# A change to a kernel

A Trainium2 kernel in raw Bass. Each change is traced through the code before it is run; then its result is given, and at the end why.

## The inputs

From the reference program:

~~~python
kernel_name = 'mk_flamingo_gated_d1_seqx_r4_4439c9'
~~~

The reference program's inputs, by name, type and shape:

~~~text
x: float32 [4, 512, 512]
ctx_2048: float32 [4, 512, 512]
g_xattn: float32 [1]
g_ffn: float32 [1]
L0_ffn_Wa: float32 [512, 1536]
L0_ffn_Wp: float32 [512, 512]
L0_ffn_w_std: float32 [16]
L0_ffn_w_rec: float32 [16]
~~~

## The kernel

This version passes the check below. Parts that the changes do not touch are left out, as marked.

~~~python
import concourse.bass as bass
from concourse import mybir
from concourse.alu_op_type import AluOpType as ALU
from contextlib import ExitStack
FP32 = mybir.dt.float32
FP32R = mybir.dt.float32r
BF16 = mybir.dt.bfloat16
U16 = mybir.dt.uint16
U32 = mybir.dt.uint32
ACT = mybir.ActivationFunctionType
AX = mybir.AxisListType
B, T, C = 4, 512, 512
H, D, R = 16, 32, 8
DS = D - R
P = 128
PV_ROWS = 64 + D + 1
NT = T // P
NK = C // P
NF = 3 * C
STEPS = H // 2
SLOTS = 4
SCALE = float(D) ** -0.5
FP8_MAX, ACT_EPS, W_EPS, LN_EPS = 448.0, 1e-4, 1e-6, 1e-5
MAGIC, MIN_NORMAL, EXPONENT_BITS = 1.5 * 2.0 ** 20, 2.0 ** -6, 0x7F80
MAX_UNITS = [[(3, 0)], [(2, 0), (0, 384)], [(1, 0)]]
EXP_UNITS = [[(0, 0)], [(1, 0), (3, 384)], [(2, 0)]]
PROB_COL = [0, 512, 1024, 896]
UNIT_COL = [0, 512, 1024]
UNIT_LEN = [512, 512, 256]
FILL = [
    ["Q2", "K2", "", ""],
    ["Q3", "W0", "", "W1"],
    ["K3", "W2", "", "W3"],
    ["X0", "X1", "", "S0"],
    ["X2 S1", "X3", "", "S2"],
    ["H0 S3", "H1", "", "H2"],
    ["H3", "q0", "", "k0"],
    ["q1", "k1", "", ""],
]
DOWN = {(1, 0): [0], (1, 2): [1], (2, 0): [2], (2, 2): [3], (2, 3): [4], (3, 0): [5], (3, 3): [6], (4, 0): [7]}
DVE_CHAIN, POOL_CHAIN = 43, 11
def pieces(gap, more):
    for name in gap.split():
        if more or name[0] in "VQK":
            yield name[0], int(name[1])
class Chain:
    def __init__(self, eng, sem):
        self.eng, self.sem, self.base, self.n = eng, sem, 0, 0
    def __call__(self, ins, wait=lambda eng, sem, count: eng.wait_ge(sem, count)):
        self.n += 1
        ins.then_inc(self.sem, 1)
        wait(self.eng, self.sem, self.base + self.n)
    def at(self, base):
        self.base, self.n = base, 0
def flamingo_block(nc, x, ctx, g_xattn, g_ffn, wa, wp, w_std, w_rec, out):
    es = ExitStack()
    with es:
        def sb(name, shape, dt=FP32):
            return es.enter_context(nc.sbuf_tensor(name, shape, dt))
        def pb(name, dt=FP32):
            return es.enter_context(nc.psum_tensor(name, [P, 512], dt))
        def sem(name):
            return es.enter_context(nc.semaphore(name))
# ... lines 64 to 79 left out
        def magic(n, k):
            if isinstance(n, int):
                place = (values if k < NT else x_all[:, 1, 2, :])[:, 256 * (k % 2):256 * (k % 2) + 256]
            else:
                place = y[:, k % 2, 256:512]
            return place.bitcast(BF16)
        ident = sb("ident", [P, P])
        ident_bf = sb("ident_bf", [P, P], BF16)
        future = sb("future", [P, P], BF16)
# ... lines 89 to 91 left out
        neg_half = sb("neg_half", [P, NT])
        spare = x_all[:, 1, 0, :]
        swap = spare[:, 256:256 + H * R].bitcast(U32).rearrange("p (h e) -> p h e", h=H)
        half = spare[:, 384:384 + 2 * H].rearrange("p (q h) -> p q h", q=2)
        tails = [x_all[:, 1, 1 + 2 * (i // 2), 256 * (i % 2):256 * (i % 2) + 2 * H * R]
                 .rearrange("p (q h e) -> p q h e", q=2, h=H) for i in range(NK)]
        late_raw = qk_hi[:].bitcast(FP32).rearrange("p g w t -> p (g w t)")[:, 0:NF]
        raw_w = [work[:, 0:NF], work[:, NF:2 * NF], work[:, 2 * NF:3 * NF], late_raw]
        raw_wp = y[:]
        first_x = qk_lo[:].bitcast(FP32).rearrange("p g w t -> p (g w) t")
        w_amax, w_top = sb("w_amax", [P, NT * NK]), sb("w_top", [P, NT * NK])
        w_up, w_down = sb("w_up", [P, NT * NK]), sb("w_down", [P, NT * NK])
        x_amax = sb("x_amax", [P, NT, NK])
        x_up, x_down = sb("x_up", [P, NT, NK]), sb("x_down", [P, NT, NK])
        bn1, mv1 = sb("bn1", [P, NT, 6]), sb("mv1", [P, NT, 2])
        bn2, mv2 = sb("bn2", [P, NT, 6]), sb("mv2", [P, NT, 2])
        rstd1, rstd2 = sb("rstd1", [P, NT]), sb("rstd2", [P, NT])
        row_max = sb("row_max", [P, 8])
        neg_max = sb("neg_max", [8, P], FP32R)
        rden = sb("rden", [P, 8])
        max_bank = [pb("max_bank0"), pb("max_bank1")]
        exp_bank = [pb("exp_bank0"), pb("exp_bank1")]
        pv_bank = pb("pv_bank")
        turn_bank = pb("turn_bank")
        turned_max = exp_bank[0][0:8, 0:P]
        mm_bank = [pb("mm_bank0"), pb("mm_bank1")]
        y_bank = [exp_bank[0], exp_bank[1], turn_bank, exp_bank[1]]
        s_begun = sem("s_begun")
        s_const = sem("s_const")
        s_cleared = sem("s_cleared")
        s_small = sem("s_small")
        s_tanh = sem("s_tanh")
        s_root = sem("s_root")
        s_wload = [sem(f"s_wload{i}") for i in range(NK + 1)]
        s_wscaled = sem("s_wscaled")
# ... lines 127 to 149 left out
        s_sm, s_max = sem("s_sm"), sem("s_max")
        s_mt, s_neg = sem("s_mt"), sem("s_neg")
        s_st, s_exp = sem("s_st"), sem("s_exp")
        s_causal = sem("s_causal")
        s_pv = sem("s_pv")
        s_pvcopy, s_pvt = sem("s_pvcopy"), sem("s_pvt")
        s_norm = sem("s_norm")
        s_yt, s_yhi, s_ylo = sem("s_yt"), sem("s_yhi"), sem("s_ylo")
        s_wpmm = sem("s_wpmm")
        s_outt = sem("s_outt")
# ... lines 160 to 162 left out
        FIRST_OUT = NT
        def wait_apart(eng, sem, count):
            if not isinstance(count, int):
                count = eng.to_reg(count)
                eng.wait_ge(s_begun, 1)
            eng.wait_ge(sem, count)
        def per_batch(eng, body):
            with eng.Fori(0, B - 1) as b:
                body(b, True)
            body(B - 1, False)
        FIRST_TURNS = [(name[0], int(name[1])) for name in "W0 X0 W1 W2 X1 W3 X2 X3 H0 H1 H2 H3".split()]
        def first_bank(p):
            return (turn_bank, exp_bank[0])[p % 2]
        block = es.enter_context(nc.Block())
        @block.sync
        def _(sp):
# ... lines 179 to 181 left out
            def load_tiles(n, parity):
                for i in range(NT):
                    sp.dma_start(x_all[:, parity, i, :], x_v[n, i, :, :]).then_inc(s_xload[i], 16)
            def load_ctx(n):
                for i in range(NT):
                    if isinstance(n, int):
                        src, dst = ctx_v[n, i, :, :], ctx_raw[:, i, :]
                    else:
                        src, dst = ctx_v[bass.ds(n, 1), i, :, :].rearrange("a p c -> p a c"), ctx_raw[:, i:i + 1, :]
                    sp.dma_start(dst, src).then_inc(s_ctxload[i], 16)
# ... lines 192 to 213 left out
            def body(b, more, ctx_more):
                if more:
                    for i in range(NT):
                        if isinstance(b, int):
                            dst, src = x_all[:, (b + 1) % 2, i, :], x_v[b + 1, i, :, :]
                        else:
                            dst = x_all[:, bass.ds((b + 1) % 2, 1), i, :]
                            src = x_v[bass.ds(b + 1, 1), i, :, :].rearrange("a p c -> p a c")
                        sp.dma_start(dst, src).then_inc(s_xload[i], 16)
                for u in range(SLOTS, STEPS):
                    stack(b, u)
                if ctx_more:
                    wait_apart(sp, s_scaled, 8 * b + 8 + NT)
                    load_ctx(b + 2)
                if more:
                    for u in range(SLOTS):
                        stack(b + 1, u)
                for i in range(NT):
                    wait_apart(sp, s_outt, FIRST_OUT + NT * b + i + 1)
                    if not isinstance(b, int):
                        sp.dma_start(out_v[bass.ds(b, 1), i, :, :].rearrange("a p c -> p a c"),
                                     x_all[:, bass.ds(b % 2, 1), i, :]).then_inc(s_store, 16)
                    else:
                        sp.dma_start(out_v[b, i, :, :], x_all[:, b % 2, i, :]).then_inc(s_store, 16)
                wait_apart(sp, s_store, 16 * NT * b + 16 * NT)
# ... lines 239 to 243 left out
        def _(pool):
            chain = Chain(pool, s_pool)
            pool.memset(neg_half[:], -0.5).then_inc(s_begun, 1)
            chain(pool.memset(ident[:], 0.0))
            chain(pool.affine_select(out=ident[:], in_=ident[:], compare_op=ALU.not_equal, fill=1.0,
                                     base=0, pattern=[[-1, P]], channel_multiplier=1))
            pool.tensor_copy(ident_bf[:], ident[:]).then_inc(s_const, 1)
            chain(pool.memset(future[:], 0.0))
            pool.affine_select(out=future[:], in_=future[:], compare_op=ALU.is_ge, fill=-3.0e38,
                               base=0, pattern=[[-1, P]], channel_multiplier=1).then_inc(s_const, 1)
            pool.wait_ge(s_const, 2)
# ... lines 255 to 257 left out
            chain(pool.memset(half, 0.5))
            def top(n):
                wait_apart(pool, s_amax, n + 1)
                pool.partition_all_reduce(w_top[:], w_amax[:], P, bass.bass_isa.ReduceOp.max).then_inc(s_top, 1)
            def inv_std(n, mv, rstd, lo, hi, var_sem, rstd_sem, count):
                wait_apart(pool, var_sem, count)
                chain(pool.tensor_scalar(rstd[:, lo:hi], mv[:, lo:hi, 1], LN_EPS, None, ALU.add))
                pool.tensor_tensor(rstd[:, lo:hi], rstd[:, lo:hi], neg_half[:, lo:hi], ALU.pow).then_inc(rstd_sem, 1)
            def inv_std1(n):
                inv_std(n, mv1, rstd1, 0, NT, s_var1, s_rstd1, n + 1)
            def inv_std2(n, pair):
                inv_std(n, mv2, rstd2, 2 * pair, 2 * pair + 2, s_x1, s_rstd2, NT * n + 2 * pair + 2)
            def blocks(ap):
                return ap.rearrange("p (k c) -> p k c", k=NK)
            def spread(scales):
                return scales.unsqueeze(2).broadcast_to([P, NK, P])
            def scale_up(n, k):
                buf = tile_buf[:, k % 4, :]
                if k < NT:
# ... lines 277 to 282 left out
                pool.tensor_tensor(blocks(buf), blocks(src), spread(up), ALU.mult).then_inc(s_scaled, 1)
            def quantise(n, k):
                buf = tile_buf[:, k % 4, :]
                pool.wait_ge(s_magic, 8 * n + k + 1)
                chain(pool.tensor_tensor(buf, buf, magic(n, k), ALU.add))
                pool.tensor_tensor(buf, buf, magic(n, k), ALU.subtract).then_inc(s_round, 1)
            def zero_future(b, u, j):
                wait_apart(pool, s_exp, 48 * b + 6 * u + 3 * j + 3)
                three = prob[j].rearrange("p (a c) -> p a c", c=256)[:, 0:5:2, 0:P]
                pool.affine_select(out=three, in_=three, compare_op=ALU.is_ge, fill=0.0,
                                   base=0, pattern=[[0, 3], [1, P]], channel_multiplier=-1)
                fourth = prob[j][:, PROB_COL[3]:PROB_COL[3] + P]
                last = pool.affine_select(out=fourth, in_=fourth, compare_op=ALU.is_ge, fill=0.0,
                                          base=0, pattern=[[1, P]], channel_multiplier=-1)
                if j:
                    last.then_inc(s_causal, 1)
# ... lines 299 to 311 left out
            def first_scale_up(i):
                pool.wait_ge(s_xscale, i - 1)
                buf = blocks(first_x[:, i, :])
                pool.tensor_tensor(buf, buf, spread(x_up[:, i, :]), ALU.mult).then_inc(s_scaled, 1)
            def first_round(i):
                buf = first_x[:, i, :]
                pool.wait_ge(s_magic, NT + i - 1)
                chain(pool.tensor_tensor(buf, buf, magic(0, NT + i), ALU.add))
                pool.tensor_tensor(buf, buf, magic(0, NT + i), ALU.subtract).then_inc(s_round, 1)
            inv_std1(0)
            top(0)
            scale_up(0, 0)
            scale_up(0, 1)
            for k in range(NT):
                quantise(0, k)
                if k + 2 < NT:
                    scale_up(0, k + 2)
            first_scale_up(2)
            first_scale_up(3)
            first_round(2)
            first_round(3)
            pool.wait_ge(s_small, 64)
            chain(pool.tensor_scalar(wsr_root[:], wsr[:], 1e-8, None, ALU.max))
            pool.tensor_tensor(wsr_root[:], wsr_root[:], half, ALU.pow).then_inc(s_root, 1)
            weight_lo(0)
            weight_lo(1)
            inv_std2(0, 0)
            weight_lo(2)
            inv_std2(0, 1)
            weight_lo(3)
            pool.wait_ge(s_whi, NK + 1)
            pool.tensor_tensor(wp_lo[:], raw_wp, wp_hi[:].bitcast(FP32), ALU.subtract).then_inc(s_wlo, 1)
            pool.sem_inc(s_scaled, 2)
            pool.sem_inc(s_round, 2)
            first = chain.n
            def body(b, more):
                n = b + 1
                chain.at(first + POOL_CHAIN * b)
                before = {0: [(top, ()), (scale_up, (0,)), (scale_up, (1,))], 4: [(inv_std2, (0,))], 5: [(inv_std2, (1,))]}
                after = {0: [(quantise, (0,)), (scale_up, (2,)), (quantise, (1,)), (inv_std1, ()), (scale_up, (3,))],
                         1: [(quantise, (2,)), (quantise, (3,)), (scale_up, (4,))],
                         2: [(scale_up, (5,)), (quantise, (4,)), (quantise, (5,)), (scale_up, (6,))],
                         3: [(scale_up, (7,)), (quantise, (6,)), (quantise, (7,))]}
                for u in range(STEPS):
                    for f, a in before.get(u, []) if more else []:
                        f(n, *a)
                    zero_future(b, u, 0)
                    zero_future(b, u, 1)
                    for f, a in after.get(u, []) if more else []:
                        f(n, *a)
                if more:
                    assert chain.n == POOL_CHAIN, chain.n
            per_batch(pool, body)
        @block.tensor
        def _(pe):
            def split_product(dst, l_hi, l_lo, r_hi, r_lo, done):
                for k in range(NK):
                    pe.matmul(dst, l_hi(k), r_hi(k), start=(k == 0), stop=False)
                    pe.matmul(dst, l_hi(k), r_lo(k), start=False, stop=False)
                    last = pe.matmul(dst, l_lo(k), r_hi(k), start=False, stop=(k == NK - 1))
                last.then_inc(done, 1)
            def turn(src, done, bank=turn_bank):
                for k in range(NK):
                    last = pe.transpose(bank[:, P * k:P * k + P], src[:, P * k:P * k + P], ident[:])
                last.then_inc(done, 1)
            def rows_of(t, i):
                return lambda k: t[:, k, P * i:P * i + P]
            def cols_of(t, lo, n):
                return lambda k: t[:, k, lo:lo + n]
            def side(kind, i, n, more, first=False):
                if kind in "WX":
                    k = i + (NT if kind == "X" else 0)
                    pe.wait_ge(s_quant, 8 * n + k + 1)
                    if k:
                        pe.wait_ge(s_tlo, 12 * n + k)
                    turn(tile_buf[:, k % 4, :], s_turn)
                elif kind == "H":
                    pe.wait_ge(s_hn, NT * n + i + 1)
                    pe.wait_ge(s_tlo, 12 * n + 8 + i)
                    turn(tile_buf[:, i % 4, :], s_turn)
                elif kind == "S":
                    if i >= 2:
                        pe.wait_ge(s_x1, NT * n + i - 1)
                    elif not first:
                        pe.wait_ge(s_qklo, 8 * n - 1 + i)
                    pe.wait_ge(s_tlo, 2 * NT if first else 12 * n + NT + i + 1)
                    split_product(mm_bank[i % 2][:], rows_of(xt_hi, i), rows_of(xt_lo, i),
                                  cols_of(wt_hi, 0, C), cols_of(wt_lo, 0, C), s_cross)
                elif kind == "V":
                    if i < 2:
                        pe.wait_ge(s_qklo, 1 + i if first else 8 * n + 3 + i)
                    else:
                        pe.wait_ge(s_vcopy, NT * n + i - 1)
                    split_product(mm_bank[i % 2][:], rows_of(xt_hi, i), rows_of(xt_lo, i),
                                  cols_of(w_hi, 2 * C, C), cols_of(w_lo, 2 * C, C), s_v)
                else:
                    w, g = (0 if kind in "qQ" else 1), i
                    if g == 0:
                        pe.wait_ge(s_x1, NT * n + 3 + w)
                    elif g == 2:
                        pe.wait_ge(s_vcopy, NT * n + 3 + w)
                        pe.wait_ge(s_qklo, 8 * n + 3 + w)
                        pe.wait_ge(s_outt, FIRST_OUT + NT * n - 1 + w)
                    else:
                        pe.wait_ge(s_qklo, 8 * n + 2 * g - 1 + w)
                    if g == 0:
                        pe.wait_ge(s_tlo, 12 * n + 12)
                    at = C * w + P * g
                    split_product(mm_bank[w][:], cols_of(w_hi, at, P), cols_of(w_lo, at, P),
                                  cols_of(xt_hi, 0, T), cols_of(xt_lo, 0, T), s_qk)
            def scores_for_max(n, u, j, k, first=False):
                s, unit = u % SLOTS, 3 * j + k
                if unit == 0:
                    pe.wait_ge(s_stack[s], 192 * (2 * n + u // SLOTS + 1))
                if unit >= 2 or not first:
                    pe.wait_ge(s_max, 48 * n + 6 * u + unit - 1)
                bank = max_bank[unit % 2]
                for i, col in MAX_UNITS[k]:
                    width = P * (i + 1)
                    pe.matmul(bank[:, col:col + width], q_stack[0:96, s, j, P * i:P * i + P],
                              k_stack[0:96, s, j, 0:width], start=True, stop=False)
                    last = pe.matmul(bank[:, col + P * i:col + width], ident_bf[:], future[:],
                                     start=False, stop=True)
                last.then_inc(s_sm, 1)
            def transpose_max(n, u):
                pe.wait_ge(s_max, 48 * n + 6 * u + 6)
                pe.transpose(turned_max, row_max[:], ident[:]).then_inc(s_mt, 1)
            def scores_t(b, u, j, k):
                s, unit = u % SLOTS, 3 * j + k
                if unit == 0:
                    pe.wait_ge(s_negrow[s], 16 * (2 * b + u // SLOTS + 1))
                if unit >= 2:
                    pe.wait_ge(s_exp, 48 * b + 6 * u + unit - 1)
                bank = exp_bank[unit % 2]
                for i, col in EXP_UNITS[k]:
                    last = pe.matmul(bank[:, col:col + T - P * i], k_stack[0:97, s, j, P * i:P * i + P],
                                     q_stack[0:97, s, j, P * i:T], start=True, stop=True)
                last.then_inc(s_st, 1)
            def weighted_values(b, u):
                if u == 0:
                    pe.wait_ge(s_vcopy, NT * b + NT)
                else:
                    pe.wait_ge(s_norm, 8 * b + u)
                pe.wait_ge(s_causal, 8 * b + u + 1)
                for m in range(NT):
                    for j in range(2):
                        last = pe.matmul(pv_bank[64 * j:64 * j + D + 1, P * m:T], v_aug[:, m, 2 * u + j, :],
                                         prob[j][:, PROB_COL[m]:PROB_COL[m] + T - P * m],
                                         start=(m == 0), stop=(m == NT - 1))
                last.then_inc(s_pv, 1)
            def turn_values(b, u):
                pe.wait_ge(s_pvcopy, 8 * b + u + 1)
                for i in range(NT):
                    last = pe.transpose(pv_bank[:, P * i:P * i + PV_ROWS], values[0:PV_ROWS, P * i:P * i + P],
                                        ident[0:PV_ROWS, 0:PV_ROWS])
                last.then_inc(s_pvt, 1)
            def turn_y(b, i):
                if i == 0:
                    pe.wait_ge(s_norm, 8 * b + 8)
                if i == 3:
                    pe.wait_ge(s_ylo, NT * b + 2)
                turn(y[:, i, :], s_yt, y_bank[i])
            def out_product(b, i, more):
                if i < 2 and more:
                    pe.wait_ge(s_vcopy, NT * b + NT + 3 + i)
                elif i < 2:
                    pe.wait_ge(s_qklo, 8 * b + 7 + i)
                else:
                    pe.wait_ge(s_outt, FIRST_OUT + NT * b + i - 1)
                pe.wait_ge(s_ylo, NT * b + i + 1)
                split_product(mm_bank[i % 2][:], rows_of(wt_hi, i), rows_of(wt_lo, i),
                              cols_of(wp_hi, 0, C), cols_of(wp_lo, 0, C), s_wpmm)
# ... lines 484 to 495 left out
                        side("S", k, 0, True, first=True)
            pe.wait_ge(s_tlo, 12)
            pe.wait_ge(s_wlo, NK)
            side("q", 0, 0, True)
            side("k", 0, 0, True)
            for i in range(3):
                side("V", i, 0, True, first=True)
            pe.wait_ge(s_const, 3)
            for unit in (0, 1):
                scores_for_max(0, 0, 0, unit, first=True)
            pe.wait_ge(s_vcopy, NT - 1)
            side("q", 1, 0, True)
            for unit in (2, 3):
                scores_for_max(0, 0, unit // 3, unit % 3, first=True)
            side("V", 3, 0, True, first=True)
            for unit in (4, 5):
                scores_for_max(0, 0, 1, unit - 3, first=True)
            transpose_max(0, 0)
            pe.wait_ge(s_vcopy, NT)
            side("k", 1, 0, True)
            pe.wait_ge(s_wlo, NK + 1)
            def body(b, more):
                def fill(u, gap):
                    for kind, i in pieces(FILL[u][gap], more):
                        side(kind, i, b if kind in "VQK" else b + 1, more)
                def max_pair(n, u, pair):
                    for unit in (2 * pair, 2 * pair + 1):
                        scores_for_max(n, u, unit // 3, unit % 3)
                def exp_pair(u, pair):
                    for unit in (2 * pair, 2 * pair + 1):
                        scores_t(b, u, unit // 3, unit % 3)
                for u in range(STEPS):
                    ahead = u + 1 < STEPS
                    if ahead:
                        max_pair(b, u + 1, 0)
                    if u:
                        weighted_values(b, u - 1)
                    exp_pair(u, 0)
                    if ahead:
                        max_pair(b, u + 1, 1)
                    fill(u, 0)
                    if u:
                        turn_values(b, u - 1)
                    exp_pair(u, 1)
                    if ahead:
                        max_pair(b, u + 1, 2)
                    fill(u, 1)
                    exp_pair(u, 2)
                    fill(u, 2)
                    if ahead:
                        pe.wait_ge(s_exp, 48 * b + 6 * u + 5)
                        transpose_max(b, u + 1)
                    fill(u, 3)
                weighted_values(b, STEPS - 1)
                n = b + 1
                if more:
                    side("V", 0, n, more)
                turn_values(b, STEPS - 1)
                if more:
                    side("V", 1, n, more)
                for i in range(3):
                    turn_y(b, i)
                if more:
                    max_pair(n, 0, 0)
                    side("V", 2, n, more)
                    max_pair(n, 0, 1)
                    side("V", 3, n, more)
                    max_pair(n, 0, 2)
                turn_y(b, 3)
                out_product(b, 0, more)
                if more:
                    pe.wait_ge(s_ylo, NT * b + 1)
                    transpose_max(n, 0)
                for i in range(1, NT):
                    out_product(b, i, more)
            per_batch(pe, body)
        @block.scalar
        def _(act):
            act.dma_start(gates[:, 0:1], g_xattn.partition_broadcast(P)).then_inc(s_small, 16)
            act.dma_start(gates[:, 1:2], g_ffn.partition_broadcast(P)).then_inc(s_small, 16)
            act.dma_start(wsr[:, 0, :], w_std.partition_broadcast(P)).then_inc(s_small, 16)
            act.dma_start(wsr[:, 1, :], w_rec.partition_broadcast(P)).then_inc(s_small, 16)
            act.wait_ge(s_small, 64)
            act.activation(gates[:], gates[:], ACT.Tanh).then_inc(s_tanh, 1)
            def turned_hi(k, n):
                act.wait_ge(s_turn, 12 * n + k + 1)
                dst = (wt_hi if k < NT else xt_hi)[:, :, P * (k % 4):P * (k % 4) + P]
                act.activation(dst, turn_bank[:].rearrange("p (k c) -> p k c", k=NK), ACT.Copy).then_inc(s_thi, 1)
            def scale_down(n, k):
                act.wait_ge(s_round, 8 * n + k + 1)
                for j in range(NK):
                    down = w_down[:, NK * k + j:NK * k + j + 1] if k < NT else x_down[:, k - NT, j:j + 1]
                    part = tile_buf[:, k % 4, P * j:P * j + P]
                    last = act.activation(part, part, ACT.Copy, scale=down)
                last.then_inc(s_quant, 1)
            def qk_split_hi(w, g, n, first=False):
                if not first and w == 0:
                    for s in (2 * g % SLOTS, 2 * g % SLOTS + 1):
                        act.wait_ge(s_stack[s], 192 * (2 * n + g // 2))
                act.wait_ge(s_qk, 8 * n + 2 * g + w + 1)
                act.activation(qk_hi[:, g % 2, w, :], mm_bank[w][:], ACT.Copy).then_inc(s_qkhi, 1)
            def side(kind, i, n):
                if kind in "WXH":
                    turned_hi("WXH".index(kind) * NT + i, n)
                elif kind == "V":
                    act.wait_ge(s_v, NT * n + i + 1)
                    act.activation(v_aug[:, i, :, 0:D], mm_bank[i % 2][:].rearrange("p (h d) -> p h d", h=H),
                                   ACT.Copy).then_inc(s_vcopy, 1)
                elif kind in "qkQK":
                    qk_split_hi(0 if kind in "qQ" else 1, i, n)
            def negate_max(n, u):
                s = u % SLOTS
                act.wait_ge(s_mt, 8 * n + u + 1)
                act.activation(neg_max[:], turned_max, ACT.Copy, scale=-1.0).then_inc(s_neg, 1)
                act.wait_ge(s_neg, 8 * n + u + 1)
                act.dma_start(q_stack[96:97, s, :, :].rearrange("p j (i t) -> p (j i) t", i=NT).bitcast(FP32),
                              neg_max[:].bitcast(FP32)).then_inc(s_negrow[s], 16)
            def copy_values(b, u):
                act.wait_ge(s_pv, 8 * b + u + 1)
                act.activation(values[0:PV_ROWS, :], pv_bank[0:PV_ROWS, :], ACT.Copy).then_inc(s_pvcopy, 1)
            def exponentials(b, u, j, k):
                act.wait_ge(s_st, 48 * b + 6 * u + 3 * j + k + 1)
                act.activation(prob[j][:, UNIT_COL[k]:UNIT_COL[k] + UNIT_LEN[k]],
                               exp_bank[(3 * j + k) % 2][:, 0:UNIT_LEN[k]], ACT.Exp, scale=SCALE).then_inc(s_exp, 1)
            def first_hi(p):
                kind, i = FIRST_TURNS[p]
                act.wait_ge(s_turn, p + 1)
                act.activation((wt_hi if kind == "W" else xt_hi)[:, :, P * i:P * i + P],
                               first_bank(p)[:].rearrange("p (k c) -> p k c", k=NK), ACT.Copy).then_inc(s_thi, 1)
            def first_down(p):
# ... lines 626 to 630 left out
                for j in range(NK):
                    if kind == "W":
                        part, down = tile_buf[:, i, P * j:P * j + P], w_down[:, NK * i + j:NK * i + j + 1]
                    else:
                        part, down = first_x[:, i, P * j:P * j + P], x_down[:, i, j:j + 1]
                    last = act.activation(part, part, ACT.Copy, scale=down)
                last.then_inc(s_quant, 1)
            for p in range(2 * NT):
# ... lines 639 to 643 left out
                act.wait_ge(s_wscaled, k + 1)
                raw = raw_w[k]
                act.activation(w_hi[:, k, 0:2 * C].rearrange("p (h e) -> p h e", e=D)[:, :, 0:DS],
                               raw[:, 0:2 * H * DS].rearrange("p (h e) -> p h e", e=DS), ACT.Copy)
                act.activation(w_hi[:, k, 0:2 * C].rearrange("p (h e) -> p h e", e=D)[:, :, DS:D],
                               tails[k].rearrange("p q h e -> p (q h) e"), ACT.Copy)
                act.activation(w_hi[:, k, 2 * C:NF], raw[:, 2 * H * DS:2 * H * DS + C], ACT.Copy).then_inc(s_whi, 1)
            for p in range(2 * NT, 3 * NT):
                first_hi(p)
            qk_split_hi(0, 0, 0, first=True)
            qk_split_hi(1, 0, 0, first=True)
            act.wait_ge(s_wload[NK], 16)
            act.activation(wp_hi[:], raw_wp, ACT.Copy).then_inc(s_whi, 1)
            for i in range(3):
                side("V", i, 0)
            qk_split_hi(0, 1, 0, first=True)
            side("V", 3, 0)
            negate_max(0, 0)
            qk_split_hi(1, 1, 0, first=True)
            def body(b, more):
                def fill(u, gap):
                    for kind, i in pieces(FILL[u][gap], more):
                        side(kind, i, b if kind in "VQK" else b + 1)
                def down(u, gap):
                    for k in DOWN.get((u, gap), []) if more else []:
                        scale_down(b + 1, k)
                def exp_pair(u, pair):
                    for unit in (2 * pair, 2 * pair + 1):
                        exponentials(b, u, unit // 3, unit % 3)
                def y_hi(i):
                    act.wait_ge(s_yt, NT * b + i + 1)
                    act.activation(wt_hi[:, :, P * i:P * i + P], y_bank[i][:].rearrange("p (k c) -> p k c", k=NK),
                                   ACT.Copy).then_inc(s_yhi, 1)
                for u in range(STEPS):
                    if u:
                        copy_values(b, u - 1)
                    for pair in range(3):
                        exp_pair(u, pair)
                        down(u, pair)
                        fill(u, pair)
                    if u + 1 < STEPS:
                        negate_max(b, u + 1)
                    down(u, 3)
                    fill(u, 3)
                copy_values(b, STEPS - 1)
                if more:
                    side("V", 0, b + 1)
                    side("V", 1, b + 1)
                for i in range(3):
                    y_hi(i)
                if more:
                    side("V", 2, b + 1)
                    side("V", 3, b + 1)
                y_hi(3)
                if more:
                    negate_max(b + 1, 0)
            per_batch(act, body)
        @block.vector
        def _(dve):
            chain = Chain(dve, s_dve)
            def x_tile(n, i):
                return x_all[:, n % 2, i, :] if isinstance(n, int) else x_all[:, bass.ds(n % 2, 1), i, :]
            def like_x(ap, n):
                return ap if isinstance(n, int) else ap.unsqueeze(1)
            def ctx_maximum(n, i):
                dve.wait_ge(s_ctxload[i], 16 * n + 16)
                last = dve.tensor_reduce(w_amax[:, NK * i:NK * i + NK],
                                         ctx_raw[:, i, :].rearrange("p (k c) -> p k c", k=NK),
                                         AX.X, ALU.max, apply_absolute_value=True)
                if i == NT - 1:
                    last.then_inc(s_amax, 1)
            def scales(amax, up, down, eps):
                chain(dve.tensor_scalar(down, amax, eps, None, ALU.max))
                chain(dve.reciprocal(up, down))
                dve.tensor_scalar(up, up, FP8_MAX, None, ALU.mult)
                return dve.tensor_scalar(down, down, 1.0 / FP8_MAX, None, ALU.mult)
            def ctx_scales(n):
                dve.wait_ge(s_top, n + 1)
                scales(w_top[:], w_up[:], w_down[:], W_EPS).then_inc(s_wscale, 1)
            def x_stat(n, i):
                wait_apart(dve, s_xload[i], 16 * n + 16)
                last = dve.bn_stats(bn1[:, i, :], x_tile(n, i))
                if i == NT - 1:
                    chain(last, wait_apart)
                    for t in range(NT):
                        last = dve.bn_aggr(mv1[:, t, :], bn1[:, t, :])
                    last.then_inc(s_var1, 1)
            def layernorm_x(n, i, first=False):
                if i == 0:
                    dve.wait_ge(s_rstd1, n + 1)
# ... lines 734 to 743 left out
                else:
                    last.then_inc(s_xscale, 1)
            def rounding(n, k):
                dve.wait_ge(s_scaled, 8 * n + k + 1)
                m = magic(n, k)
                chain(dve.tensor_scalar(m.bitcast(U16), tile_buf[:, k % 4, :].bitcast(U16)[:, 1::2],
                                        EXPONENT_BITS, None, ALU.bitwise_and))
                dve.tensor_scalar(m, m, MIN_NORMAL, MAGIC, ALU.max, ALU.mult).then_inc(s_magic, 1)
            def turned_lo(k, n):
                dve.wait_ge(s_thi, 12 * n + k + 1)
                hi, lo = (wt_hi, wt_lo) if k < NT else (xt_hi, xt_lo)
                cols = slice(P * (k % 4), P * (k % 4) + P)
                dve.tensor_tensor(lo[:, :, cols], turn_bank[:].rearrange("p (k c) -> p k c", k=NK),
                                  hi[:, :, cols].bitcast(FP32), ALU.subtract).then_inc(s_tlo, 1)
            def residual(n, i):
                dve.wait_ge(s_cross, NT * n + i + 1)
                chain(dve.scalar_tensor_tensor(x_tile(n, i), like_x(mm_bank[i % 2][:], n), gates[:, 0:1],
                                               x_tile(n, i), ALU.mult, ALU.add), wait_apart)
                chain(dve.bn_stats(bn2[:, i, :], x_tile(n, i)), wait_apart)
                dve.bn_aggr(mv2[:, i, :], bn2[:, i, :]).then_inc(s_x1, 1)
            def layernorm_x1(n, i):
                if i % 2 == 0:
                    dve.wait_ge(s_rstd2, 2 * n + i // 2 + 1)
                dve.wait_ge(s_turn, 12 * n + NT + i + 1)
                dve.tensor_scalar(like_x(tile_buf[:, i, :], n), x_tile(n, i), mv2[:, i, 0:1],
                                  rstd2[:, i:i + 1], ALU.subtract, ALU.mult).then_inc(s_hn, 1)
            def qk_split_lo(w, g, n):
                dve.wait_ge(s_qkhi, 8 * n + 2 * g + w + 1)
                dve.tensor_tensor(qk_lo[:, g % 2, w, :], mm_bank[w][:], qk_hi[:, g % 2, w, :].bitcast(FP32),
                                  ALU.subtract).then_inc(s_qklo, 1)
            def side(kind, i, n):
                if kind in "WXH":
                    turned_lo("WXH".index(kind) * NT + i, n)
                elif kind == "S":
                    residual(n, i)
                elif kind in "qkQK":
                    qk_split_lo(0 if kind in "qQ" else 1, i, n)
            def maxima(n, u, j, k):
                unit = 3 * j + k
                dve.wait_ge(s_sm, 48 * n + 6 * u + unit + 1)
                for i, col in MAX_UNITS[k]:
                    last = dve.tensor_reduce(row_max[:, NT * j + i:NT * j + i + 1],
                                             max_bank[unit % 2][:, col:col + P * (i + 1)], AX.X, ALU.max)
                last.then_inc(s_max, 1)
            def normalise(b, u):
                dve.wait_ge(s_pvt, 8 * b + u + 1)
                pv = pv_bank[:].rearrange("p (i j e) -> p j i e", j=2, i=NT)
                rd = rden[:].rearrange("p (j i) -> p j i", j=2)
                chain(dve.reciprocal(rd, pv[:, :, :, D]))
                dve.tensor_tensor(y[:, :, 2 * D * u:2 * D * u + 2 * D].rearrange("p i (j d) -> p j i d", j=2),
                                  pv[:, :, :, 0:D], rd.unsqueeze(3).broadcast_to([P, 2, NT, D]),
                                  ALU.mult).then_inc(s_norm, 1)
            def first_magic(i):
                if i >= 2:
                    dve.wait_ge(s_scaled, NT + i - 1)
                m = magic(0, NT + i)
                chain(dve.tensor_scalar(m.bitcast(U16), first_x[:, i, :].bitcast(U16)[:, 1::2],
                                        EXPONENT_BITS, None, ALU.bitwise_and))
                return dve.tensor_scalar(m, m, MIN_NORMAL, MAGIC, ALU.max, ALU.mult)
            def first_rounding(i):
                buf = first_x[:, i, :]
                blocks = buf.rearrange("p (k c) -> p k c", k=NK)
                chain(dve.tensor_tensor(blocks, blocks, x_up[:, i, :].unsqueeze(2).broadcast_to([P, NK, P]), ALU.mult))
                chain(first_magic(i))
                chain(dve.tensor_tensor(buf, buf, magic(0, NT + i), ALU.add))
                dve.tensor_tensor(buf, buf, magic(0, NT + i), ALU.subtract).then_inc(s_xround, 1)
            def first_lo(p):
                kind, i = FIRST_TURNS[p]
                dve.wait_ge(s_thi, p + 1)
                hi, lo = (wt_hi, wt_lo) if kind == "W" else (xt_hi, xt_lo)
                cols = slice(P * i, P * i + P)
                dve.tensor_tensor(lo[:, :, cols], first_bank(p)[:].rearrange("p (k c) -> p k c", k=NK),
                                  hi[:, :, cols].bitcast(FP32), ALU.subtract).then_inc(s_tlo, 1)
# ... lines 817 to 832 left out
            for i in range(NT):
                x_stat(0, i)
            for i in range(NT):
                ctx_maximum(0, i)
            ctx_scales(0)
            layernorm_x(0, 0, first=True)
            rounding(0, 0)
            rounding(0, 1)
            first_rounding(0)
            layernorm_x(0, 1, first=True)
            rounding(0, 2)
            rounding(0, 3)
            first_rounding(1)
            layernorm_x(0, 2, first=True)
            first_lo(0)
            first_lo(1)
            layernorm_x(0, 3, first=True)
            first_magic(2).then_inc(s_magic, 1)
            first_lo(2)
# ... lines 852 to 863 left out
            residual(0, 2)
            layernorm_x1(0, 0)
            layernorm_x1(0, 1)
            residual(0, 3)
            first_lo(8)
            first_lo(9)
            layernorm_x1(0, 2)
            layernorm_x1(0, 3)
            first_lo(10)
            first_lo(11)
            qk_split_lo(0, 0, 0)
            qk_split_lo(1, 0, 0)
            maxima(0, 0, 0, 0)
            maxima(0, 0, 0, 1)
            qk_split_lo(0, 1, 0)
            maxima(0, 0, 0, 2)
            maxima(0, 0, 1, 0)
            maxima(0, 0, 1, 1)
            maxima(0, 0, 1, 2)
            qk_split_lo(1, 1, 0)
            dve.sem_inc(s_magic, 2)
            dve.sem_inc(s_xscale, 2)
            first = chain.n
            dve.sem_inc(s_outt, FIRST_OUT)
            own = {(0, -2): [(ctx_maximum, (0,)), (ctx_maximum, (1,))], (0, -1): [(ctx_maximum, (2,)), (ctx_maximum, (3,))],
                   (0, 0): [(ctx_scales, ()), (x_stat, (0,))],
                   (0, 1): [(rounding, (0,)), (x_stat, (1,))], (0, 2): [(rounding, (1,)), (x_stat, (2,))],
                   (0, 3): [(x_stat, (3,))],
                   (1, 0): [(rounding, (2,))], (1, 2): [(rounding, (3,))], (1, 3): [(layernorm_x, (0,))],
                   (2, -1): [(rounding, (4,))],
                   (2, 1): [(layernorm_x, (1,))], (2, 2): [(rounding, (5,))],
                   (2, 3): [(layernorm_x, (2,))],
                   (3, 0): [(layernorm_x, (3,))], (3, 1): [(rounding, (6,))], (3, 2): [(rounding, (7,))],
                   (4, 2): [(layernorm_x1, (0,)), (layernorm_x1, (1,))],
                   (5, 2): [(layernorm_x1, (2,)), (layernorm_x1, (3,))]}
            def body(b, more):
                n = b + 1
                chain.at(first + DVE_CHAIN * b)
                def fill(u, gap):
                    for kind, i in pieces(FILL[u][gap], more):
                        side(kind, i, b if kind in "VQK" else n)
                def beside(u, gap):
                    for f, a in own.get((u, gap), []) if more else []:
                        f(n, *a)
                def max_pair(n, u, pair):
                    for unit in (2 * pair, 2 * pair + 1):
                        maxima(n, u, unit // 3, unit % 3)
                for u in range(STEPS):
                    if u + 1 < STEPS:
                        max_pair(b, u + 1, 0)
                    beside(u, -2)
                    if u + 1 < STEPS:
                        max_pair(b, u + 1, 1)
                    beside(u, -1)
                    fill(u, 0)
                    if u:
                        normalise(b, u - 1)
                    beside(u, 0)
                    if u + 1 < STEPS:
                        max_pair(b, u + 1, 2)
                    for gap in (1, 2, 3):
                        fill(u, gap)
                        beside(u, gap)
                normalise(b, STEPS - 1)
                def y_lo(i):
                    dve.wait_ge(s_yhi, NT * b + i + 1)
                    dve.tensor_tensor(wt_lo[:, :, P * i:P * i + P], y_bank[i][:].rearrange("p (k c) -> p k c", k=NK),
                                      wt_hi[:, :, P * i:P * i + P].bitcast(FP32), ALU.subtract).then_inc(s_ylo, 1)
                for i in range(3):
                    y_lo(i)
                if more:
                    for pair in range(3):
                        max_pair(n, 0, pair)
                y_lo(3)
                for i in range(NT):
                    dve.wait_ge(s_wpmm, NT * b + i + 1)
                    dve.scalar_tensor_tensor(x_tile(b, i), like_x(mm_bank[i % 2][:], b), gates[:, 1:2],
                                             x_tile(b, i), ALU.mult, ALU.add).then_inc(s_outt, 1)
                if more:
                    assert chain.n == DVE_CHAIN, chain.n
            per_batch(dve, body)
_INS = ["x", "ctx_2048", "g_xattn", "g_ffn", "L0_ffn_Wa", "L0_ffn_Wp", "L0_ffn_w_std", "L0_ffn_w_rec"]
def kernel(**inputs):
# ... lines 947 to 951 left out
    for name in _INS:
        a = np.ascontiguousarray(inputs[name])
        arrays[f"in_{name}"] = a
        args.append(nc.dram_tensor(f"in_{name}", a.shape, mybir.dt.from_np(a.dtype), kind="ExternalInput").ap())
    out = nc.dram_tensor("out", (B, T, C), FP32, kind="ExternalOutput").ap()
# ... lines 957 to 960 left out
~~~

## The check

Each version is built for the chip and then run in the instruction-level simulator with its race detector on. The run must end, and the outputs must be finite and agree with the reference within bounds. A version can fail by a data race, a semaphore race, a deadlock, NaN or inf, wrong values, a read of memory that it has not written, or a refusal by the build. The simulator fills memory that was never written with NaN and refuses most reads of bytes that still belong to an earlier tile.

## Change 1, to the kernel above

~~~diff
--- before.py
+++ after.py
@@ -28,16 +28,16 @@
 UNIT_COL = [0, 512, 1024]
 UNIT_LEN = [512, 512, 256]
 FILL = [
-    ["Q2", "K2", "", ""],
+    ["Q2", "", "K2", ""],
     ["Q3", "W0", "", "W1"],
     ["K3", "W2", "", "W3"],
-    ["X0", "X1", "", "S0"],
-    ["X2 S1", "X3", "", "S2"],
-    ["H0 S3", "H1", "", "H2"],
-    ["H3", "q0", "", "k0"],
-    ["q1", "k1", "", ""],
+    ["X0", "X1", "S0", "X2"],
+    ["S1", "X3", "S2", ""],
+    ["S3", "H0", "", "H1"],
+    ["H2", "H3", "q0", ""],
+    ["k0", "", "q1", "k1"],
 ]
-DOWN = {(1, 0): [0], (1, 2): [1], (2, 0): [2], (2, 2): [3], (2, 3): [4], (3, 0): [5], (3, 3): [6], (4, 0): [7]}
+DOWN = {(1, 0): [0], (1, 3): [1], (2, 0): [2], (2, 3): [3, 4], (3, 0): [5], (3, 2): [6], (4, 0): [7]}
 DVE_CHAIN, POOL_CHAIN = 43, 11
 def pieces(gap, more):
     for name in gap.split():
@@ -106,7 +106,7 @@
         bn1, mv1 = sb("bn1", [P, NT, 6]), sb("mv1", [P, NT, 2])
         bn2, mv2 = sb("bn2", [P, NT, 6]), sb("mv2", [P, NT, 2])
         rstd1, rstd2 = sb("rstd1", [P, NT]), sb("rstd2", [P, NT])
-        row_max = sb("row_max", [P, 8])
+        row_max = sb("row_max", [P, 2, 8])
         neg_max = sb("neg_max", [8, P], FP32R)
         rden = sb("rden", [P, 8])
         max_bank = [pb("max_bank0"), pb("max_bank1")]
@@ -435,7 +435,7 @@
                 last.then_inc(s_sm, 1)
             def transpose_max(n, u):
                 pe.wait_ge(s_max, 48 * n + 6 * u + 6)
-                pe.transpose(turned_max, row_max[:], ident[:]).then_inc(s_mt, 1)
+                pe.transpose(turned_max, row_max[:, u % 2, :], ident[:]).then_inc(s_mt, 1)
             def scores_t(b, u, j, k):
                 s, unit = u % SLOTS, 3 * j + k
                 if unit == 0:
@@ -510,7 +510,6 @@
             side("V", 3, 0, True, first=True)
             for unit in (4, 5):
                 scores_for_max(0, 0, 1, unit - 3, first=True)
-            transpose_max(0, 0)
             pe.wait_ge(s_vcopy, NT)
             side("k", 1, 0, True)
             pe.wait_ge(s_wlo, NK + 1)
@@ -529,30 +528,30 @@
                     if ahead:
                         max_pair(b, u + 1, 0)
                     if u:
+                        pe.wait_ge(s_exp, 48 * b + 6 * u - 1)
+                    transpose_max(b, u)
+                    fill(u, 0)
+                    if u:
                         weighted_values(b, u - 1)
                     exp_pair(u, 0)
                     if ahead:
                         max_pair(b, u + 1, 1)
-                    fill(u, 0)
+                    fill(u, 1)
                     if u:
                         turn_values(b, u - 1)
                     exp_pair(u, 1)
                     if ahead:
                         max_pair(b, u + 1, 2)
-                    fill(u, 1)
+                    fill(u, 2)
                     exp_pair(u, 2)
-                    fill(u, 2)
-                    if ahead:
-                        pe.wait_ge(s_exp, 48 * b + 6 * u + 5)
-                        transpose_max(b, u + 1)
                     fill(u, 3)
-                weighted_values(b, STEPS - 1)
                 n = b + 1
                 if more:
                     side("V", 0, n, more)
-                turn_values(b, STEPS - 1)
+                weighted_values(b, STEPS - 1)
                 if more:
                     side("V", 1, n, more)
+                turn_values(b, STEPS - 1)
                 for i in range(3):
                     turn_y(b, i)
                 if more:
@@ -563,9 +562,6 @@
                     max_pair(n, 0, 2)
                 turn_y(b, 3)
                 out_product(b, 0, more)
-                if more:
-                    pe.wait_ge(s_ylo, NT * b + 1)
-                    transpose_max(n, 0)
                 for i in range(1, NT):
                     out_product(b, i, more)
             per_batch(pe, body)
@@ -658,7 +654,6 @@
                 side("V", i, 0)
             qk_split_hi(0, 1, 0, first=True)
             side("V", 3, 0)
-            negate_max(0, 0)
             qk_split_hi(1, 1, 0, first=True)
             def body(b, more):
                 def fill(u, gap):
@@ -674,17 +669,20 @@
                     act.wait_ge(s_yt, NT * b + i + 1)
                     act.activation(wt_hi[:, :, P * i:P * i + P], y_bank[i][:].rearrange("p (k c) -> p k c", k=NK),
                                    ACT.Copy).then_inc(s_yhi, 1)
+                def evacuate(u, gap):
+                    down(u, gap)
+                    fill(u, gap)
                 for u in range(STEPS):
+                    negate_max(b, u)
+                    evacuate(u, 0)
                     if u:
                         copy_values(b, u - 1)
-                    for pair in range(3):
-                        exp_pair(u, pair)
-                        down(u, pair)
-                        fill(u, pair)
-                    if u + 1 < STEPS:
-                        negate_max(b, u + 1)
-                    down(u, 3)
-                    fill(u, 3)
+                    exp_pair(u, 0)
+                    evacuate(u, 1)
+                    exp_pair(u, 1)
+                    evacuate(u, 2)
+                    exp_pair(u, 2)
+                    evacuate(u, 3)
                 copy_values(b, STEPS - 1)
                 if more:
                     side("V", 0, b + 1)
@@ -695,8 +693,6 @@
                     side("V", 2, b + 1)
                     side("V", 3, b + 1)
                 y_hi(3)
-                if more:
-                    negate_max(b + 1, 0)
             per_batch(act, body)
         @block.vector
         def _(dve):
@@ -782,7 +778,7 @@
                 unit = 3 * j + k
                 dve.wait_ge(s_sm, 48 * n + 6 * u + unit + 1)
                 for i, col in MAX_UNITS[k]:
-                    last = dve.tensor_reduce(row_max[:, NT * j + i:NT * j + i + 1],
+                    last = dve.tensor_reduce(row_max[:, u % 2, NT * j + i:NT * j + i + 1],
                                              max_bank[unit % 2][:, col:col + P * (i + 1)], AX.X, ALU.max)
                 last.then_inc(s_max, 1)
             def normalise(b, u):
@@ -885,17 +881,16 @@
             dve.sem_inc(s_xscale, 2)
             first = chain.n
             dve.sem_inc(s_outt, FIRST_OUT)
-            own = {(0, -2): [(ctx_maximum, (0,)), (ctx_maximum, (1,))], (0, -1): [(ctx_maximum, (2,)), (ctx_maximum, (3,))],
-                   (0, 0): [(ctx_scales, ()), (x_stat, (0,))],
-                   (0, 1): [(rounding, (0,)), (x_stat, (1,))], (0, 2): [(rounding, (1,)), (x_stat, (2,))],
-                   (0, 3): [(x_stat, (3,))],
-                   (1, 0): [(rounding, (2,))], (1, 2): [(rounding, (3,))], (1, 3): [(layernorm_x, (0,))],
-                   (2, -1): [(rounding, (4,))],
-                   (2, 1): [(layernorm_x, (1,))], (2, 2): [(rounding, (5,))],
-                   (2, 3): [(layernorm_x, (2,))],
-                   (3, 0): [(layernorm_x, (3,))], (3, 1): [(rounding, (6,))], (3, 2): [(rounding, (7,))],
-                   (4, 2): [(layernorm_x1, (0,)), (layernorm_x1, (1,))],
-                   (5, 2): [(layernorm_x1, (2,)), (layernorm_x1, (3,))]}
+            own = {(0, -1): [(ctx_maximum, (0,)), (ctx_maximum, (1,)), (ctx_maximum, (2,)), (ctx_maximum, (3,))],
+                   (0, 0): [(ctx_scales, ())], (0, 1): [(x_stat, (0,)), (x_stat, (1,))],
+                   (0, 2): [(rounding, (0,)), (x_stat, (2,))], (0, 3): [(x_stat, (3,)), (rounding, (1,))],
+                   (1, -1): [(rounding, (2,))], (1, 1): [(rounding, (3,))], (1, 2): [(layernorm_x, (0,))],
+                   (2, -1): [(layernorm_x, (1,))],
+                   (2, 0): [(rounding, (4,))], (2, 2): [(rounding, (5,)), (layernorm_x, (2,))],
+                   (2, 3): [(layernorm_x, (3,))],
+                   (3, 0): [(rounding, (6,))], (3, 1): [(rounding, (7,))],
+                   (5, -1): [(layernorm_x1, (0,)), (layernorm_x1, (1,))],
+                   (5, 1): [(layernorm_x1, (2,)), (layernorm_x1, (3,))]}
             def body(b, more):
                 n = b + 1
                 chain.at(first + DVE_CHAIN * b)
@@ -911,17 +906,18 @@
                 for u in range(STEPS):
                     if u + 1 < STEPS:
                         max_pair(b, u + 1, 0)
-                    beside(u, -2)
+                    beside(u, -1)
+                    fill(u, 0)
+                    beside(u, 0)
                     if u + 1 < STEPS:
                         max_pair(b, u + 1, 1)
-                    beside(u, -1)
-                    fill(u, 0)
+                    fill(u, 1)
+                    beside(u, 1)
                     if u:
                         normalise(b, u - 1)
-                    beside(u, 0)
                     if u + 1 < STEPS:
                         max_pair(b, u + 1, 2)
-                    for gap in (1, 2, 3):
+                    for gap in (2, 3):
                         fill(u, gap)
                         beside(u, gap)
                 normalise(b, STEPS - 1)
~~~

### Trace

1. The diff, in order.
- `FILL`: moves K2, X2, S0 to S3, H0 to H3 and q0, k0, q1, k1 between gaps. Touches `mm_bank`, `turn_bank`, `s_turn`, `s_qk`, `s_cross`.
- `DOWN`: k=1 moves to (1,3), k=3 and 4 to (2,3), k=6 to (3,2). Touches `s_round`, `s_quant`.
- `row_max` becomes `[P, 2, 8]`; the transpose and `maxima` index it by `u % 2`.
- Tensor prologue: `transpose_max(0, 0)` removed.
- Tensor body: `transpose_max(b, u)` moves to the start of step u behind `s_exp >= 48b+6u-1`; fills shift; the tail reorders V0, V1, `weighted_values` and `turn_values`; the `s_ylo` wait and `transpose_max(n, 0)` go.
- Scalar: `negate_max` moves to the head of the step; `evacuate` does down then fill, and gap 2 now sits between `exp_pair(u, 1)` and `exp_pair(u, 2)`.
- Vector: `own` and the order of fill, beside and maxima change.
- The pool stream has no hunk.

2. Is `row_max` safe with the transpose later? `maxima(b, u+2)` reuses parity u%2 and waits on `s_sm` from `scores_for_max(b, u+2)`. The tensor queue issues that in step u+1, after `transpose_max(b, u)`. The Trainium skill's TensorE page says matmuls start and complete in program order, so the read is done. At the batch edge, `maxima(n, 0)` takes parity 0, last read by the transpose of u=6. Closed. The added size is 32 bytes per partition.

3. Is `exp_bank[0]` free for `turned_max`? For u=3 the wait is 48b+17, which is unit 4 of u=2, the last user of that bank. For u=0 of a later batch, `out_product(b-1, 3)` has waited `s_ylo` for all four tiles, covering the removed wait. For b=0 the prologue waited `s_tlo` 12. `scores_t` unit 0 then waits `s_negrow`, which follows the scalar read of `turned_max`. Closed.

4. `neg_max` is rewritten by `negate_max(u)` after `s_mt`. The tensor engine passed `s_negrow` of u-1 before issuing that transpose, so the DMA had finished reading. `prob` is rewritten by `exp_pair(u, 0)` after `copy_values(u-1)` waits `s_pv`. `v_aug` is rewritten by the V0 copy only after `copy_values(7)`. All three are ordered.

5. Do the turn counts keep their order? W0 to W3, X0 to X3 and H0 to H3 still run in order: (1,1), (1,3), (2,1), (2,3), (3,0), (3,1), (3,3), (4,1), (5,1), (5,3), (6,0), (6,1). S0 at (3,2) needs X0; S3 at (5,0) needs X3 from (4,1). Each producer is earlier. The `own` table still holds eight roundings, four `layernorm_x`, four `x_stat` and four `layernorm_x1`, so `DVE_CHAIN` is unaffected. Every key is among gaps -1 to 3, which are all called.

6. Waits for b=0, n=1, steps 0 to 2. `down(1, 0)` waits `s_round` 9, from `quantise(1, 0)` in the pool's `after[0]`, behind `zero_future(0, 0, 1)`. That needs `s_exp` 6, and the scalar queue has finished step 0. Available. `down(1, 3)` waits 10, also from `after[0]`. `down(2, 0)` waits 11, from `after[1]`, behind `s_exp` 12, complete by then. `down(2, 3)` for k=3 waits 12, from `after[1]`. For k=4 it waits 13, from `after[2]`, behind `s_exp` 18; gap 3 comes after `exp_pair(2, 2)`, so 18 is reached. `quantise(1, 4)` also needs `rounding(4)`, issued at (2,0). These run.

7. Step 3: does k=6 still get its rounding in time? The scalar queue now runs:
`negate_max(0, 3)`, evacuate 0 (k=5, X0), `copy_values(0, 2)`, `exp_pair(3, 0)`, evacuate 1, `exp_pair(3, 1)`, then evacuate 2, whose first item is `scale_down(1, 6)`.
Its wait is `act.wait_ge(s_round, 8 * n + k + 1)`, that is 15.
At this point exponentials have raised `s_exp` to 18+4 = 22.

8. Who brings `s_round` to 15? The prologue gives four from `quantise(0, k)`, two from `first_round` and two from `sem_inc(s_round, 2)`, a base of 8. Then `quantise(1, 0)` to `quantise(1, 5)` give 14. The fifteenth is `quantise(1, 6)`, listed in `3: [(scale_up, (7,)), (quantise, (6,)), (quantise, (7,))]` of `after`.
The pool loop runs `zero_future(b, u, 0)` and `zero_future(b, u, 1)` before any `after[3]` item. The second waits `48 * b + 6 * u + 3 * j + 3` = 18+3+3 = 24 on `s_exp`.
Only `exponentials(0, 3, 1, 1)` and `exponentials(0, 3, 1, 2)`, the units of `exp_pair(3, 2)`, supply 23 and 24. They sit behind `scale_down(1, 6)` on the scalar queue.

9. Could something break that cycle? The pool waits for `s_exp` 24; the scalar engine must first pass `s_round` 15; that comes only from the pool after 24. The waits are in one in-order stream each, and the printed increments of `s_exp` and `s_round` offer no other source. The partly hidden `scale_up` cannot help, since its calls in `after[3]` also stand behind the pool wait. In the old code k=6 was at (3,3), run after `exp_pair(3, 2)`, so the count 24 was already reached.

10. The vector engine joins the stall: `rounding(7)` at (3,1) waits `s_scaled` 16 from `scale_up(1, 7)`, also in `after[3]`. Alone this would clear, since the tensor queue can issue `max_pair(4, 2)` on `s_max` counts 27 and 28 from the second pair, and S0 needs no blocked vector result. With the scalar engine held, it never clears.

11. Remaining places: K2 at (0,2) waits `s_vcopy`, `s_qklo` and `s_outt` counts already due. In the tail, V0 and V1 wait `s_qklo` 8n+3 and 8n+4, given by q1 and k1 at (7,2) and (7,3). The bodies of `stack` and `layernorm_x` are partly left out, but the cycle does not use them.

12. Weighing: no race or illegal operand was found in the traced accesses. The cycle between `scale_down(1, 6)` and `zero_future(0, 3, 1)` arises in the first batch at step 3 on every schedule. The forecast is a deadlock, before any output is stored.

Verdict before the run: it deadlocks (chance of passing: 2 in 100).

### Result

The version deadlocked.

~~~text
DeadlockException: Deadlock detected!
simulate(): machine quiescent with 12 timeline(s) still parked — deadlock:
  Core 0: ACT waits for PL, PL waits for ACT.
  The program has branches, so an instruction said to be still to come may never run.
  Core 0: ACT is stuck at I-3180 (Activation, kernel.py:585): s_round (Sem132) is 14 and must be >= 15. PL I-792 (TensorTensor, kernel.py:288) adds 1 on each pass of its loop, and PL is stuck in that loop at I-890; 7 more instructions would add to it.
  Core 0: PL is stuck at I-890 (TensorScalarAffineSelect, kernel.py:292): s_exp (Sem158) is 22 and must be >= 24. ACT I-2982 (Activation, kernel.py:614) adds 1 on each pass of its loop, and ACT is stuck in that loop at I-3180; 95 more instructions would add to it.
  Core 0: PE is stuck at I-1719 (RegisterAlu, just
~~~

## Trying a fix

Steps 7 to 9 found it: ACT at I-3180 is `scale_down(1, 6)`, with `s_round` 14 of 15; PL at I-890 is `zero_future(0, 3, 1)`, with `s_exp` 22 of 24. The PE line is cut. Moving k=6 to (3,3) lets `exp_pair(3, 2)` run first.

~~~diff
--- before.py
+++ after.py
@@ -38,5 +38,5 @@
     ["k0", "", "q1", "k1"],
 ]
-DOWN = {(1, 0): [0], (1, 3): [1], (2, 0): [2], (2, 3): [3, 4], (3, 0): [5], (3, 2): [6], (4, 0): [7]}
+DOWN = {(1, 0): [0], (1, 3): [1], (2, 0): [2], (2, 3): [3, 4], (3, 0): [5], (3, 3): [6], (4, 0): [7]}
 DVE_CHAIN, POOL_CHAIN = 43, 11
 def pieces(gap, more):
~~~

With k=6 at (3,3), `s_exp` reaches 24 before the wait, so the pool can run `scale_up(1, 7)` and `quantise(1, 6)`. `evacuate` still scales before the X2 turn in that gap. `rounding(7)` at (3,1) holds the vector queue until then, but the tensor queue needs only `s_max` 27 and 28 and finished tiles for S0. No count changes. The main risk is a left-out wait in `stack` or `layernorm_x` that the stall hid. Chance of passing: 86 in 100.

The patched version passed the check.

The patched version ended with outputs in bounds and no race reported, in the simulator and not on a chip. The patch cures the fault: k=6 returns to (3,3), its place before the change, where X2's turn still follows it. It gives up only the earlier scaling of that tile; the other moves stay. The other `scale_down` waits in `DOWN` already follow the exponentials they depend on, so nothing more needs mending.

## Why change 1 failed

Each stream executes its waits in order, so a wait must not stand ahead of increments that its own supplier needs first; this follows from the code. Before the change, `(3, 3): [6]` stood after the last pair of exponentials and protected the same Pool order. A chip would hang too (not run); the Trainium skill's page on debugging hangs lists unsatisfiable semaphore waits as a cause.

The trace in hindsight. Steps 7 to 9 decided it. Two slips, both in step 1. It says `DOWN` moves "k=3 and 4 to (2,3)"; k=4 already stood in `(2, 3): [4]`, and only k=3 moved there, from `(2, 2)`. It also lists S0 to S3 among the pieces of `FILL` moved between gaps; S1 stays at (4,0) and S3 at (5,0), and only S0 and S2 change gap. Neither slip affects the finding.

The deadlock shows that no unseen line supplied the missing counts. The pass agrees with step 10 that `rounding(7)` at (3,1) clears once the scalar stream is free: the patch leaves it in place. The failing run could not show the absence of races after step 3 of the first batch; the patched version's pass supports it in the simulator.

To carry over. When work on one engine moves ahead of increments it used to follow, trace the other engine's in-order path to each awaited count, and check that it needs none of the increments now queued behind the moved wait.
